# A change to a kernel

A Trainium2 kernel in raw Bass. Each change is traced through the code before it is run; then its result is given, and at the end why.

## The inputs

The reference program's inputs, by name, type and shape:

~~~text
x: float32 [16, 64, 128, 128]
L0_conv_weight: float32 [64, 64, 3, 3]
L1_conv_dictionary: float32 [1024, 512]
~~~

## The kernel

This version passes the check below. Parts that the changes do not touch are left out, as marked.

~~~python
import numpy as np
import concourse.bass as bass
from concourse import mybir
from contextlib import ExitStack
F32 = mybir.dt.float32
F16 = mybir.dt.float16
BF16 = mybir.dt.bfloat16
U32 = mybir.dt.uint32
ALU = mybir.AluOpType
ACT = mybir.ActivationFunctionType
AX = mybir.AxisListType
P = 128
CIN = 64
W = 128
PAIRS = 64
# ... lines 16 to 19 left out
ATOMS = 512
NA = ATOMS // P
KMAX = 5
T = 4
GROUPS = 2
TILES = T * GROUPS
# ... lines 26 to 31 stand in the diff
SLOTS = GROUPS * KMAX * T
GN_EPS = 1e-5
# ... lines 34 to 66 stand in the diff
    ctx = ExitStack()
    with ctx:
        def sb(name, shape, dt=F32):
            return ctx.enter_context(nc.sbuf_tensor(name, shape, dt))
        def sem(name):
            return ctx.enter_context(nc.semaphore(name))
        xa = [sb(f"xa{n}", [P, PAIRS + 2, W]) for n in range(2)]
        xn = sb("xn", [P, XN_RING, CP + 1, W + 2])
        z = sb("z", [P, 2, 2, PATCH, P])
        dn = sb("dn", [P, ND, ATOMS])
# ... lines 77 to 80 left out
        hot = sb("hot", [P, T, ATOMS], BF16)
        mask = sb("mask", [P, T, ATOMS], F16)
        ce = sb("ce", [P, KMAX, ATOMS])
        ct = sb("ct", [P, NA, T * P])
        junk = sb("junk", [P, 4, ATOMS], BF16)
        count = sb("count", [P, ATOMS], F16)
        ident = sb("ident", [P, P])
        avg = sb("avg", [P, P])
        top8 = sb("top8", [P, T, 8])
        idx8 = sb("idx8", [P, T, 8], U32)
        which = sb("which", [P, GROUPS, KMAX, T])
        hsel = sb("hsel", [P, GROUPS, KMAX, T])
        v = sb("v", [P, GROUPS, KMAX, KMAX, T])
        rd = sb("rd", [P, GROUPS, KMAX, T])
        nl = sb("nl", [P, GROUPS, KMAX, KMAX, T])
        na = sb("na", [P, GROUPS, KMAX, T])
        sq = sb("sq", [P, KMAX, T])
# ... lines 98 to 106 stand in the diff
        gen_ps = [ctx.enter_context(nc.psum_tensor(f"gen_ps{n}", [P, ATOMS], F32)) for n in range(2)]
        ct_ps = ctx.enter_context(nc.psum_tensor("ct_ps", [P, NA, P], F32))
        score = [ctx.enter_context(nc.psum_tensor(f"score{n}", [P, ATOMS], F32)) for n in range(2)]
        st_ps = ctx.enter_context(nc.psum_tensor("st_ps", [P, ATOMS], F32))
        setup(nc, ctx, sem, w_taps, atoms, ident_in, avg_in, gram, dn, dt_, wc, h, u, count, ident, avg,
              rd, gen_ps, ct_ps, st_ps)
        x_loaded = [sem(f"x_loaded{q}") for q in range(QUARTERS)]
        x_edge = [sem(f"x_edge{n}") for n in range(2)]
        vector_passed = sem("vector_passed")
# ... lines 116 to 122 stand in the diff
        xn_ready = sem("xn_ready")
        conv_done = sem("conv_done")
        x1_ready = sem("x1_ready")
        x1_stats = sem("x1_stats")
# ... lines 127 to 129 left out
        h_updated = sem("h_updated")
        h_masked = sem("h_masked")
        score_ready = sem("score_ready")
        top_found = sem("top_found")
# ... lines 134 to 142 stand in the diff
        ce_turned = sem("ce_turned")
        ct_ready = sem("ct_ready")
        recon_done = sem("recon_done")
# ... lines 146 to 163 stand in the diff
            if loop:
                return True, True, True
            return i < images, 1 <= i <= images, i >= 2
        block = ctx.enter_context(nc.Block())
        @block.sync
        def _(sp):
            for q in range(QUARTERS):
                loaded(sp, q, 0, 0)
            sp.wait_ge(x_edge[0], 16)
            for q in range(QUARTERS // 2):
                sp.wait_ge(x_loaded[q], 16)
                loaded(sp, q, 1, 1)
            def stop_until(sem_, value):
                sp.wait_ge(sem_, value)
                sp.sem_inc(sync_passed, 1)
            def period(i, par, loop=False):
                own, b, p = parts(i, loop)
# ... lines 181 to 187 stand in the diff
                        if p:
                            stop_until(out_stored[q], at(i, 16, -16))
                        elif i == 1:
                            stop_until(x_loaded[q], 16)
                            if q == QUARTERS - 1:
                                stop_until(x_edge[1], 16)
                        if not (isinstance(i, int) and i == 0):
                            loaded(sp, q, i, par)
# ... lines 196 to 202 stand in the diff
                            stop_until(out_stored[q], at(i, 16, 0))
                            loaded(sp, q, i + 1, 1 - par)
# ... lines 205 to 251 stand in the diff
                    act.wait_ge(gn_step, at(img, 2 * GN_STEPS, 2 * GN_STEPS))
                    if not (isinstance(img, int) and img == 0 and t < 2):
                        act.wait_ge(corr_done, at(img, TILES, t - 1))
                    for ph in range(2):
                        rows = xa[q][:, 1 + t * TP + ph:1 + (t + 1) * TP:2, :]
                        last = act.activation(z[:, t % 2, ph].rearrange("p j (h w) -> p h w j", h=TP // 2),
                                              rows.rearrange("p h (w j) -> p h w j", j=PATCH), ACT.Identity,
                                              scale=fac[q][:, 1, 0:1], bias=fac[q][:, 1, 1:2])
                    last.then_inc(z_ready, 1)
                elif kind == "h":
                    t, = a
                    img = i - 1 if t >= T else i
                    act.wait_ge(corr_done, at(img, TILES, t + 1))
                    if not (isinstance(img, int) and img == 0):
                        act.wait_ge(picked, at(img, GROUPS * PICKS, (t // T + 1) * PICKS - GROUPS * PICKS))
                    act.activation(h[:, t, :], gen_ps[t % 2][:], ACT.Copy).then_inc(h_ready, 1)
                elif kind == "xn":
                    c, = a
                    if c == 0:
                        act.wait_ge(gn_step, at(i, 2 * GN_STEPS, GN_STEPS))
                        for n in range(2):
                            act.wait_ge(x_edge[n], at(i, 16, 16))
                    if not (isinstance(i, int) and i == 0 and c < XN_RING):
                        act.wait_ge(conv_done, at(i, CHUNKS, c - XN_RING + 1))
                    for tau in range(2):
                        src = 1 - tau
                        ps_, pd = slice(64 * src, 64 * src + 64), slice(64 * tau, 64 * tau + 64)
                        rows = slice(c * CP + tau, c * CP + tau + CP + 1)
                        sc, bi = fac[par][ps_, 0, 0:1], fac[par][ps_, 0, 1:2]
                        act.activation(xn[pd, c % XN_RING, :, 1:W + 1], xa[par][ps_, rows, :], ACT.Identity,
                                       scale=sc, bias=bi)
                        for to, of in ((0, W - 1), (W + 1, 0)):
# ... lines 284 to 295 stand in the diff
                    if b:
                        if k > 0:
                            act.wait_ge(h_masked, at(img, LATER, (g * (KMAX - 1) + k - 1) * T + t + 1))
                        else:
                            act.wait_ge(h_ready, at(img, TILES, g * T + t + 1))
                        if not (isinstance(img, int) and img == 0 and s < 2):
# ... lines 302 to 354 stand in the diff
                        .rearrange("p h (w j) -> p j h w", j=PATCH)[:, pj]
# ... lines 356 to 378 stand in the diff
                else:
                    stop_until(gn_root, at(i, 2, n + 1))
                    dve.reciprocal(gsc[:, 5:6], gsc[:, 4:5]).then_inc(gn_step, 1)
                    after(6)
                    dve.tensor_tensor(gsc[:, 6:7], gsc[:, 3:4], gsc[:, 5:6], ALU.mult).then_inc(gn_step, 1)
                    after(7)
                    dve.tensor_scalar(gsc[:, 7:8], gsc[:, 6:7], gsc[:, 4:5], 0.5, ALU.add, ALU.mult)\
                        .then_inc(gn_step, 1)
                    after(8)
                    dve.reciprocal(fac[par][:, n, 0:1], gsc[:, 7:8]).then_inc(gn_step, 1)
                    after(9)
                    dve.tensor_scalar(fac[par][:, n, 1:2], gsc[:, 0:1], -1.0, fac[par][:, n, 0:1], ALU.mult, ALU.mult)\
                        .then_inc(gn_step, 1)
            def pursuit_step(img, g, k, between):
                base = (g * KMAX + k) * T
                later = (g * (KMAX - 1) + k - 1) * T
                picks = g * PICKS + T * sum(1 + j for j in range(k))
                def search(t):
                    n = base + t
                    stop_until(score_ready, at(img, SLOTS, n + 1))
                    dve.max(top8[:, t, :], score[n % 2][:]).then_inc(top_found, 1)
                def locate(t):
                    n = base + t
                    if k:
                        dve.wait_ge(row_loaded[t], at(img, 16 * GROUPS * (KMAX - 1), 16 * (g * (KMAX - 1) + k)))
                    stop_until(top_found, at(img, SLOTS, n + 1))
# ... lines 405 to 419 stand in the diff
                            out=junk[:, n % 4, :], in0=h[:, g * T + t, :] if j < 0 else u[:, t, j, :],
                            in1=hot[:, t, :], scale=1.0, scalar=0.0, op0=ALU.mult, op1=ALU.add,
# ... lines 422 to 430 stand in the diff
                        one_hot(t - 1)
                    locate(t)
                    if t > 0:
                        between(base + t - 1)
                        pick(t - 1)
                one_hot(T - 1)
# ... lines 437 to 483 stand in the diff
                done = g * ALG + (1 if k == 0 else 6 * k)
                dve.wait_ge(alg_step, at(img, GROUPS * ALG, done))
                for j in range(k):
                    for t in range(T):
                        if j == 0:
                            dve.wait_ge(row_loaded[t], at(img, 16 * GROUPS * (KMAX - 1), 16 * (g * (KMAX - 1) + k + 1)))
                        else:
                            dve.wait_ge(row_step, at(img, GROUPS * ROWS, rows + (j - 1) * T + t + 1))
                        dve.scalar_tensor_tensor(u[:, t, k, :], u[:, t, j, :], nl[:, g, k, j, t:t + 1], u[:, t, k, :],
                                                 ALU.mult, ALU.add).then_inc(row_step, 1)
                for t in range(T):
                    if k == 0:
                        dve.wait_ge(row_loaded[t], at(img, 16 * GROUPS * (KMAX - 1), 16 * (g * (KMAX - 1) + 1)))
                    else:
                        dve.wait_ge(row_step, at(img, GROUPS * ROWS, rows + (k - 1) * T + t + 1))
                    hh = h[:, g * T + t, :]
# ... lines 500 to 510 stand in the diff
                            for t in range(T):
# ... lines 512 to 525 stand in the diff
            def turn(img, g):
                for t in range(T):
                    n = g * T + t
                    for j in range(KMAX):
                        pe.wait_ge(ce_ready, at(img, TILES * KMAX, n * KMAX + j + 1))
                        if j == 0 and not (isinstance(img, int) and img == 0 and n == 0):
                            pe.wait_ge(ct_ready, at(img, TILES, n))
                        for a in range(NA):
                            last = pe.matmul(ct_ps[:, a, :], ce[:, j, a * P:(a + 1) * P], ident[:], is_transpose=True,
                                             start=(j == 0 and a == 0), stop=(j == KMAX - 1), skip_group_check=True)
                        last.then_inc(ce_turned, 1)
            def recon(img, g):
                for d in range(ND):
                    if d == 0:
                        pe.wait_ge(ct_ready, at(img, TILES, (g + 1) * T))
                    if d < 2:
                        after = img + 1 if g else img
                        pe.wait_ge(h_ready, at(after, TILES, (T if g else TILES) - 1 + d)
                                   if not (isinstance(after, int) and after >= images) else at(images - 1, TILES, TILES))
                    else:
                        pe.wait_ge(recon_added, at(img, GROUPS * ND, g * ND + d - 1))
# ... lines 547 to 549 left out
            def correlate(img, half):
                for t in range(half * T, half * T + T):
                    pe.wait_ge(z_ready, at(img, TILES, t + 1))
                    if t % T >= 2:
                        pe.wait_ge(h_ready, at(img, TILES, t - 1))
                    elif not (isinstance(img, int) and img == 0):
                        pe.wait_ge(recon_added, at(img, GROUPS * ND, (1 + half) * ND - GROUPS * ND - 1 + t % T))
                    elif half:
                        pe.wait_ge(h_ready, t - 1)
                    for d in range(ND):
                        last = pe.matmul(gen_ps[t % 2][:], z[:, t % 2, d // PATCH, d % PATCH, :], dn[:, d, :],
                                         start=(d == 0), stop=(d == ND - 1))
# ... lines 562 to 568 stand in the diff
                for c in range(CHUNKS):
                    pe.wait_ge(xn_ready, at(i, CHUNKS, c + 1))
                    if not (isinstance(i, int) and i == 0 and c < 2):
                        pe.wait_ge(x1_ready, at(i, CHUNKS, c - 1))
                    for m in range(2 * TAPS):
                        rows, tap = divmod(m, TAPS)
                        last = pe.matmul(conv_ps[c % 2][:], wc[:, m, :], xn[:, c % XN_RING, rows:rows + CP, tap:tap + W],
                                         start=(m == 0), stop=(m == 2 * TAPS - 1))
                    last.then_inc(conv_done, 1)
# ... lines 578 to 583 stand in the diff
                if own:
                    average(i, 0)
                    convolve(i)
                if b:
                    turn(i - 1, 0)
                if own:
                    average(i, 1)
                if b:
# ... lines 592 to 599 stand in the diff
    atoms_in = sem("atoms_in")
# ... lines 601 to 615 left out
    with nc.Block() as block:
        @block.sync
        def _(sp):
            sp.dma_start(dn[:], atoms).then_inc(atoms_in, 16)
            sp.dma_start(ident[:], ident_in).then_inc(consts_in, 16)
            sp.dma_start(avg[:], avg_in).then_inc(consts_in, 16)
            sp.wait_ge(cleared, 1)
# ... lines 623 to 629 left out
            sp.wait_ge(taps_in, 16 * 6)
            for a in range(NA):
                sp.wait_ge(gram_copied, 2 * a + 2)
                sp.dma_start(gram[a * P:(a + 1) * P, :], u[:, a, 0, :]).then_inc(gram_out, 16)
            sp.wait_ge(gram_out, 16 * NA)
        @block.gpsimd
        def _(pool):
# ... lines 637 to 640 left out
        def _(act):
            act.wait_ge(atoms_in, 16)
            for d in range(ND):
                act.activation(u[:, d // 2, d % 2, :], dn[:, d, :], ACT.Square).then_inc(squared, 1)
            act.wait_ge(summed, 1)
            act.activation(h[:, 0, :], st_ps[:], ACT.Sqrt).then_inc(rooted, 1)
            for n in range(2 * NA):
                act.wait_ge(turned, n + 1)
                a, half = divmod(n, 2)
                act.activation(dt_[:, a, half * 4:half * 4 + 4, :], ct_ps[:], ACT.Copy).then_inc(turned_copied, 1)
        @block.vector
        def _(dve):
# ... lines 653 to 658 left out
            dve.reciprocal(h[:, 2, :], h[:, 1, :]).then_inc(inverse, 1)
# ... lines 660 to 678 left out
        def _(pe):
# ... lines 680 to 721 left out
~~~

## The check

Each version is built for the chip and then run in the instruction-level simulator with its race detector on. The run must end, and the outputs must be finite and agree with the reference within bounds. A version can fail by a data race, a semaphore race, a deadlock, NaN or inf, wrong values, a read of memory that it has not written, or a refusal by the build. The simulator fills memory that was never written with NaN and refuses most reads of bytes that still belong to an earlier tile. The race detector takes semaphore waits and drains, with what follows from them, as order. Queue order serves between TensorE's matmuls and transposes, except in the row-tile case below; on another engine it does not order a compute instruction's write after an earlier compute instruction's read, whatever the distance. It also counts as data races, when nothing orders them, two engines on one PSUM bank and 32-partition quadrant, reads included; two matmuls from different row tiles of one tiling mode into one bank and quadrant; and two Pool instructions in which different Q7 cores both read or both write the same 16 partitions, the cores being counted from each operand's start partition. A wait on an engine's compute instruction covers its earlier compute instructions. Most reads of SBUF or PSUM bytes last written under another tensor's name are refused, padding included.

## Change 1, to the kernel above

~~~diff
--- before.py
+++ after.py
@@ -26,6 +26,8 @@
 TP = PAIRS // TILES
 CP = 4
 CHUNKS = PAIRS // CP
+SP = 8
+SUMS = 2 * (PAIRS // SP) + 2
 QUARTERS = 4
 QP = PAIRS // QUARTERS
 XN_RING = 4
@@ -34,33 +36,56 @@
 NORM_EPS = 1e-10
 DIAG_EPS = 1e-5
 GN_STEPS = 10
-PICKS = T * sum(1 + k for k in range(KMAX))
+PICKS = T * (sum(1 + k for k in range(KMAX - 1)) + 1)
 ROWS = T * sum(range(KMAX - 1))
-ALG = 1 + 6 * (KMAX - 1) - 1 + 1 + 2 * (KMAX - 1)
+ALG = 1 + 6 * (KMAX - 2) - 1
+SOLVE = 6 + 1 + 2 * (KMAX - 1)
 VECTOR_PLAN = {
-    1: [("ra", 1, 0), ("xs", 0)], 2: [("xs", 1), ("ra", 1, 1)], 3: [("ra", 1, 2), ("ra", 1, 3)],
-    4: [("ra", 1, 4), ("ra", 1, 5)], 5: [("ra", 1, 6)], 6: [("ra", 1, 7)],
-    9: [("xs", 2)], 10: [("xs", 3), ("gn", 0, 0)], 11: [("gn", 0, 1), ("gn", 0, 2)],
-    13: [("ca", 0), ("ca", 1)], 14: [("ca", 2), ("ca", 3)], 15: [("ca", 4)], 16: [("ca", 5), ("ca", 6)],
-    17: [("ca", 7), ("ca", 8)], 18: [("ca", 9)], 19: [("ca", 10)], 21: [("ca", 11)],
-    22: [("ca", 12)], 23: [("ca", 13)], 24: [("ca", 14)],
-    25: [("ca", 15), ("ce", 0, 0), ("zs",), ("gn", 1, 0)], 26: [("ce", 0, 1), ("ce", 0, 2)],
+    0: [("co", 1), ("ce", 1, 0), ("ce", 1, 1)], 1: [("ce", 1, 2)],
+    2: [("ce", 1, 3), ("ra", 1, 0), ("ra", 1, 1)], 3: [("ra", 1, 2)], 4: [("ra", 1, 3), ("ra", 1, 4)],
+    5: [("ra", 1, 5), ("ra", 1, 6)], 6: [("ra", 1, 7)], 11: [("gn", 0, 1), ("gn", 0, 2)],
+    13: [("ca", 0), ("ca", 1)], 14: [("ca", 2), ("ca", 3), ("zs", 0), ("zs", 1)], 15: [("ca", 4), ("zs", 2)],
+    16: [("ca", 5), ("ca", 6), ("zs", 3), ("zs", 4)], 17: [("ca", 7), ("ca", 8), ("zs", 5), ("zs", 6)],
+    18: [("ca", 9), ("zs", 7), ("zs", 8)], 19: [("ca", 10), ("zs", 9)], 21: [("ca", 11), ("zs", 10), ("co", 0)],
+    22: [("ca", 12), ("zs", 11)], 23: [("ca", 13), ("zs", 12)], 24: [("ca", 14), ("zs", 13)],
+    25: [("ca", 15), ("zs", 14), ("ce", 0, 0), ("zs", 15), ("gn", 1, 0)], 26: [("ce", 0, 1), ("ce", 0, 2)],
     27: [("ce", 0, 3), ("gn", 1, 1)], 28: [("gn", 1, 2)], 29: [("ra", 0, 0)], 30: [("ra", 0, 1), ("ra", 0, 2)],
     31: [("ra", 0, 3)], 32: [("ra", 0, 4), ("ra", 0, 5)], 33: [("ra", 0, 6)], 34: [("ra", 0, 7)],
 }
+POOL_PLAN = {
+    0: [("vp", 1, 3)], 16: [("vp", 0, 0)], 17: [("vp", 0, 1)], 18: [("vp", 0, 2)], 19: [("vp", 0, 3)],
+    37: [("vp", 1, 0)], 38: [("vp", 1, 1)], 39: [("vp", 1, 2)],
+}
 SCALAR_PLAN = {
-    0: [("ct", 1, 2)], 1: [("ct", 1, 3)],
-    3: [("z", 4)], 4: [("z", 5)], 7: [("h", 4), ("z", 6)], 8: [("h", 5), ("z", 7)], 9: [("h", 6)], 10: [("h", 7)],
-    11: [("rt", 0)], 12: [("xn", 0), ("xn", 1), ("xn", 2)], 13: [("xn", 3), ("xn", 4)], 14: [("xn", 5), ("xn", 6)],
-    15: [("xn", 7)], 16: [("xn", 8), ("xn", 9)], 17: [("xn", 10)], 18: [("xn", 11), ("xn", 12)],
-    20: [("xn", 13)], 22: [("xn", 14)], 23: [("xn", 15)],
-    26: [("ct", 0, 0)], 27: [("ct", 0, 1), ("ct", 0, 2)], 28: [("ct", 0, 3), ("rt", 1)],
-    30: [("z", 0)], 31: [("z", 1)], 35: [("h", 0), ("z", 2)], 36: [("h", 1), ("z", 3)],
-    37: [("h", 2)], 38: [("h", 3)],
+    0: [("vs", 1, 2), ("vs", 1, 3)], 1: [("sm", 0), ("ct", 1, 0)], 2: [("ct", 1, 1), ("ct", 1, 2)],
+    3: [("ct", 1, 3), ("z", 4)], 4: [("z", 5), ("sm", 1)], 5: [("sm", 2)], 6: [("sm", 3), ("me",), ("sv", 0)],
+    7: [("h", 4), ("z", 6), ("sv", 1)], 8: [("h", 5), ("z", 7), ("sv", 2)], 9: [("h", 6), ("sv", 3), ("va",)],
+    10: [("h", 7)], 11: [("rt", 0)], 12: [("xn", 0), ("xn", 1), ("xn", 2)], 13: [("xn", 3), ("xn", 4)],
+    14: [("xn", 5), ("xn", 6)], 15: [("xn", 7)], 16: [("xn", 8), ("xn", 9)], 17: [("vs", 0, 0), ("xn", 10)],
+    18: [("vs", 0, 1), ("xn", 11), ("xn", 12)], 19: [("vs", 0, 2)], 20: [("xn", 13), ("vs", 0, 3)],
+    22: [("xn", 14)], 23: [("xn", 15)], 26: [("ct", 0, 0)], 27: [("ct", 0, 1), ("ct", 0, 2)],
+    28: [("ct", 0, 3), ("rt", 1)], 30: [("z", 0)], 31: [("z", 1)], 35: [("h", 0), ("z", 2)],
+    36: [("h", 1), ("z", 3)], 37: [("h", 2)], 38: [("h", 3), ("vs", 1, 0)], 39: [("vs", 1, 1)],
 }
-OWN = ("xs", "ca", "zs", "gn", "xn", "rt")
+OWN = ("sm", "me", "sv", "va", "ca", "zs", "gn", "xn", "rt")
+def lag(what, s):
+    kind, n = what[0], what[-1]
+    if kind in OWN or (kind in "zh" and n < T):
+        return 0
+    return 2 if kind not in "zh" and what[1] == 1 and s < SLOTS // 2 else 1
+class Image:
+    def __init__(self, turn, n):
+        self.turn, self.n = turn, n
+    def __sub__(self, less):
+        return Image(self.turn, self.n - less)
+    def __add__(self, more):
+        return Image(self.turn, self.n + more)
+def number(image):
+    return image if isinstance(image, int) else image.turn * 2 + image.n
 def at(image, per_image, n):
-    return image * per_image + n
+    if isinstance(image, int):
+        return image * per_image + n
+    return image.turn * (2 * per_image) + (image.n * per_image + n)
 def preact_conv_pursuit(nc, x, w_taps, atoms, ident_in, avg_in, out):
     images = x.shape[0]
     gram = nc.dram_tensor("gram_rows", (ATOMS, ATOMS), F32).ap()
@@ -98,9 +123,15 @@
         ss = sb("ss", [P, T])
         dd = sb("dd", [P, T])
         xc = sb("xc", [P, GROUPS, KMAX, T])
+        sq_last = sb("sq_last", [P, KMAX - 1, T])
+        ss_last = sb("ss_last", [P, T])
+        dd_last = sb("dd_last", [P, T])
         tmp = sb("tmp", [P, KMAX, T])
-        bn = [sb(f"bn{n}", [P, CHUNKS, 6]) for n in range(2)]
-        mv = sb("mv", [P, 2])
+        bn = sb("bn", [P, CHUNKS, 6])
+        mv = sb("mv", [P, 2, 2])
+        minus_mean = sb("minus_mean", [P, 1])
+        sums = sb("sums", [P, 2, PAIRS // SP])
+        junk_sums = sb("junk_sums", [P, SP, W], BF16)
         gsc = sb("gsc", [P, 8])
         fac = [sb(f"fac{n}", [P, 2, 2]) for n in range(2)]
         conv_ps = [ctx.enter_context(nc.psum_tensor(f"conv_ps{n}", [P, CP, W], F32)) for n in range(2)]
@@ -116,7 +147,7 @@
         pool_passed = sem("pool_passed")
         sync_passed = sem("sync_passed")
         out_stored = [sem(f"out_stored{q}") for q in range(QUARTERS)]
-        x_stats = sem("x_stats")
+        x_sums = sem("x_sums")
         gn_step = sem("gn_step")
         gn_sum = sem("gn_sum")
         gn_root = sem("gn_root")
@@ -134,9 +165,13 @@
         atom_found = sem("atom_found")
         which_ready = sem("which_ready")
         hot_ready = sem("hot_ready")
+        mask_started = sem("mask_started")
         mask_ready = sem("mask_ready")
         picked = sem("picked")
         alg_step = sem("alg_step")
+        v_product = sem("v_product")
+        v_summed = sem("v_summed")
+        solve_step = sem("solve_step")
         row_step = sem("row_step")
         row_loaded = [sem(f"row_loaded{t}") for t in range(T)]
         ce_ready = sem("ce_ready")
@@ -146,18 +181,18 @@
         recon_added = sem("recon_added")
         LATER = SLOTS - GROUPS * T
         def loaded(eng, q, image, par):
-            eng.dma_start(xa[par][:, 1 + q * QP:1 + (q + 1) * QP, :], x[image][:, q * QP:(q + 1) * QP, :])\
+            eng.dma_start(xa[par][:, 1 + q * QP:1 + (q + 1) * QP, :], x[number(image)][:, q * QP:(q + 1) * QP, :])\
                 .then_inc(x_loaded[q], 16)
             if q == 0:
-                eng.dma_start(xa[par][:, PAIRS + 1, :], x[image][:, 0, :]).then_inc(x_edge[0], 16)
+                eng.dma_start(xa[par][:, PAIRS + 1, :], x[number(image)][:, 0, :]).then_inc(x_edge[0], 16)
             if q == QUARTERS - 1:
-                eng.dma_start(xa[par][:, 0, :], x[image][:, PAIRS - 1, :]).then_inc(x_edge[1], 16)
+                eng.dma_start(xa[par][:, 0, :], x[number(image)][:, PAIRS - 1, :]).then_inc(x_edge[1], 16)
         def periods(eng, period):
             period(0, 0)
             period(1, 1)
             with eng.Fori(0, (images - 2) // 2) as j:
-                period(j * 2 + 2, 0, True)
-                period(j * 2 + 3, 1, True)
+                period(Image(j, 2), 0, True)
+                period(Image(j, 3), 1, True)
             period(images, 0)
             period(images + 1, 1)
         def parts(i, loop):
@@ -181,7 +216,7 @@
                 if p:
                     stop_until(recon_added, at(i, 2 * ND, -2 * ND))
                     for q in (2, 3):
-                        sp.dma_start(out[i - 2][:, q * QP:(q + 1) * QP, :], xa[par][:, 1 + q * QP:1 + (q + 1) * QP, :])\
+                        sp.dma_start(out[number(i - 2)][:, q * QP:(q + 1) * QP, :], xa[par][:, 1 + q * QP:1 + (q + 1) * QP, :])\
                             .then_inc(out_stored[q], 16)
                 if own:
                     for q in (2, 3):
@@ -196,7 +231,7 @@
                 if b:
                     stop_until(recon_added, at(i, 2 * ND, -ND))
                     for q in (0, 1):
-                        sp.dma_start(out[i - 1][:, q * QP:(q + 1) * QP, :],
+                        sp.dma_start(out[number(i - 1)][:, q * QP:(q + 1) * QP, :],
                                      xa[1 - par][:, 1 + q * QP:1 + (q + 1) * QP, :]).then_inc(out_stored[q], 16)
                     if loop or i + 1 < images:
                         for q in (0, 1):
@@ -205,47 +240,72 @@
             period(0, 0)
             period(1, 1)
             with sp.Fori(0, (images - 4) // 2) as j:
-                period(j * 2 + 2, 0, True)
-                period(j * 2 + 3, 1, True)
+                period(Image(j, 2), 0, True)
+                period(Image(j, 3), 1, True)
             for i in range(images - 2, images + 2):
                 period(i, i % 2)
             for q in range(QUARTERS):
                 sp.wait_ge(out_stored[q], 16 * images)
         @block.gpsimd
         def _(pool):
+            def stop_until(sem_, value):
+                pool.wait_ge(sem_, value)
+                pool.sem_inc(pool_passed, 1)
+            def extra(what, i, par, back):
+                kind, *a = what
+                if kind == "vp":
+                    g, t = a
+                    pool.wait_ge(hot_ready, at(i - back, SLOTS, (g * KMAX + KMAX - 1) * T + t + 1))
+                    for j in range(KMAX - 1):
+                        pool.tensor_tensor(u[:, t, j, :], u[:, t, j, :], hot[:, t, :], ALU.mult).then_inc(v_product, 1)
             def period(i, par, loop=False):
-                _, b, _ = parts(i, loop)
-                if not b:
-                    return
+                here = own, b, p = parts(i, loop)
                 img = i - 1
                 for g in range(GROUPS):
                     for k in range(KMAX):
+                        for t in range(T if b and k > 0 else 0):
+                            n = (g * (KMAX - 1) + k - 1) * T + t
+                            pool.wait_ge(h_updated, at(img, LATER, n + 1))
+                            if k > 1:
+                                pool.wait_ge(mask_ready, at(img, TILES * (KMAX - 2),
+                                                            (g * (KMAX - 2) + k - 2) * T + t + 1))
+                            pool.tensor_tensor(h[:, g * T + t, :], h[:, g * T + t, :], mask[:, t, :], ALU.mult)\
+                                .then_inc(h_masked, 1)
                         for t in range(T):
-                            if k > 0:
-                                n = (g * (KMAX - 1) + k - 1) * T + t
-                                pool.wait_ge(h_updated, at(img, LATER, n + 1))
-                                pool.tensor_tensor(h[:, g * T + t, :], h[:, g * T + t, :], mask[:, t, :], ALU.mult)\
-                                    .then_inc(h_masked, 1)
-                        for t in range(T if k < KMAX - 1 else 0):
                             n = (g * KMAX + k) * T + t
-                            pool.wait_ge(atom_found, at(img, SLOTS, n + 1))
-                            pool.sem_inc(pool_passed, 1)
-                            pool.indirect_dma_start(u[:, t, k, :], None, gram,
-                                                    bass.IndirectOffsetOnAxis(ap=idx8[:, t, 0:1], axis=0))\
-                                .then_inc(row_loaded[t], 16)
+                            if b and k < KMAX - 1:
+                                stop_until(atom_found, at(img, SLOTS, n + 1))
+                                if k == 0 and not (isinstance(img, int) and img == 0 and g == 0):
+                                    stop_until(v_summed, at(img, TILES * (KMAX - 1), (g * T + t + 1 - T) * (KMAX - 1)))
+                                pool.indirect_dma_start(u[:, t, k, :], None, gram,
+                                                        bass.IndirectOffsetOnAxis(ap=idx8[:, t, 0:1], axis=0))\
+                                    .then_inc(row_loaded[t], 16)
+                            if b and 0 < k < KMAX - 1:
+                                pool.wait_ge(hot_ready, at(img, SLOTS, n + 1))
+                                pool.tensor_tensor(mask[:, t, :], mask[:, t, :], hot[:, t, :], ALU.subtract)\
+                                    .then_inc(mask_ready, 1)
+                            for what in POOL_PLAN.get(n, ()):
+                                if here[lag(what, n)]:
+                                    extra(what, i, par, lag(what, n))
             periods(pool, period)
         @block.scalar
         def _(act):
-            def extra(what, i, par):
+            def extra(what, i, par, back):
                 kind, *a = what
                 if kind == "ct":
                     g, t = a
-                    img = i - 2 if g and t >= 2 else i - 1
+                    img = i - back
                     n = g * T + t
                     act.wait_ge(ce_turned, at(img, TILES * KMAX, (n + 1) * KMAX))
                     if not (isinstance(img, int) and img == 0 and g == 0):
                         act.wait_ge(recon_done, at(img, GROUPS * ND, g * ND))
                     act.activation(ct[:, :, t * P:(t + 1) * P], ct_ps[:], ACT.Copy).then_inc(ct_ready, 1)
+                elif kind == "vs":
+                    g, t = a
+                    for j in range(KMAX - 1):
+                        act.wait_ge(v_product, at(i - back, TILES * (KMAX - 1), (g * T + t) * (KMAX - 1) + j + 1))
+                        act.activation(u[:, t, j, :], u[:, t, j, :], ACT.Copy,
+                                       accum_out=v[:, g, KMAX - 1, j, t:t + 1]).then_inc(v_summed, 1)
                 elif kind == "z":
                     t, = a
                     img, q = (i - 1, 1 - par) if t >= T else (i, par)
@@ -284,12 +344,35 @@
                             last = act.activation(xn[pd, c % XN_RING, :, to:to + 1],
                                                   xa[par][ps_, rows, of:of + 1], ACT.Identity, scale=sc, bias=bi)
                     last.then_inc(xn_ready, 1)
+                elif kind in ("sm", "sv"):
+                    q, = a
+                    sweep = kind == "sv"
+                    act.wait_ge(x_loaded[q], at(i, 16, 16))
+                    for n in range(q * QP // SP, (q + 1) * QP // SP):
+                        m = sweep * (PAIRS // SP + 2) + n
+                        if m or not isinstance(i, int) or i:
+                            act.wait_ge(x_sums, at(i, SUMS, m))
+                        act.activation(junk_sums[:], xa[par][:, 1 + n * SP:1 + (n + 1) * SP, :],
+                                       ACT.Square if sweep else ACT.Identity,
+                                       bias=minus_mean[:, 0:1] if sweep else 0.0,
+                                       accum_out=sums[:, sweep, n:n + 1]).then_inc(x_sums, 1)
+                elif kind == "me":
+                    n = PAIRS // SP
+                    for dst, scale in ((minus_mean[:, 0:1], -1.0 / (PAIRS * W)), (mv[:, 0, 0:1], 1.0 / (PAIRS * W))):
+                        act.wait_ge(x_sums, at(i, SUMS, n))
+                        act.activation(junk_sums[:, 0, 0:PAIRS // SP], sums[:, 0, :], ACT.Identity, scale=scale,
+                                       accum_out=dst).then_inc(x_sums, 1)
+                        n += 1
+                elif kind == "va":
+                    act.wait_ge(x_sums, at(i, SUMS, SUMS - 1))
+                    act.activation(junk_sums[:, 0, 0:PAIRS // SP], sums[:, 1, :], ACT.Identity, scale=1.0 / (PAIRS * W),
+                                   accum_out=mv[:, 0, 1:2]).then_inc(gn_step, 1)
                 elif kind == "rt":
                     n, = a
                     act.wait_ge(gn_step, at(i, 2 * GN_STEPS, n * GN_STEPS + 5))
                     act.activation(gsc[:, 4:5], gsc[:, 3:4], ACT.Sqrt).then_inc(gn_root, 1)
             def period(i, par, loop=False):
-                own, b, p = parts(i, loop)
+                here = own, b, p = parts(i, loop)
                 img = i - 1
                 for s in range(SLOTS):
                     g, k, t = s // (KMAX * T), s // T % KMAX, s % T
@@ -302,53 +385,25 @@
                             act.wait_ge(atom_found, at(img, SLOTS, s - 1))
                         act.activation(score[s % 2][:], h[:, g * T + t, :], ACT.Abs).then_inc(score_ready, 1)
                     for what in SCALAR_PLAN.get(s, ()):
-                        first = what[0] in OWN or (what[0] in "zh" and what[1] < T)
-                        second = what[0] in "zh" and what[1] >= T or what[0] == "ct" and what[1] == 0
-                        if own if first else b if second else p:
-                            extra(what, i, par)
-                if b:
-                    for t in (0, 1):
-                        extra(("ct", 1, t), i, par)
+                        if here[lag(what, s)]:
+                            extra(what, i, par, lag(what, s))
             periods(act, period)
         @block.vector
         def _(dve):
             def stop_until(sem_, value):
                 dve.wait_ge(sem_, value)
                 dve.sem_inc(vector_passed, 1)
-            def extra(what, i, par):
+            def extra(what, i, par, back):
                 kind, *a = what
-                if kind == "xs":
-                    q, = a
-                    dve.wait_ge(x_loaded[q], at(i, 16, 16))
-                    for c in range(q * CHUNKS // QUARTERS, (q + 1) * CHUNKS // QUARTERS):
-                        dve.bn_stats(bn[0][:, c, :], xa[par][:, 1 + c * CP:1 + (c + 1) * CP, :]).then_inc(x_stats, 1)
-                elif kind == "ca":
+                if kind == "ca":
                     c, = a
                     dve.wait_ge(conv_done, at(i, CHUNKS, c + 1))
                     dve.wait_ge(xn_ready, at(i, CHUNKS, min(c + 2, CHUNKS)))
                     dst = xa[par][:, 1 + c * CP:1 + (c + 1) * CP, :]
                     dve.tensor_tensor(dst, conv_ps[c % 2][:], dst, ALU.add).then_inc(x1_ready, 1)
-                    if c > 0:
-                        x1_stat(i, par, c - 1)
-                elif kind == "zs":
-                    x1_stat(i, par, CHUNKS - 1)
-                elif kind == "gn":
-                    gn_part(i, par, *a)
-                elif kind == "ce":
-                    g, t = a
-                    img = i - 1
-                    n = g * T + t
-                    for j in range(KMAX):
-                        if t == 0 and j == 0:
-                            dve.wait_ge(which_ready, at(img, GROUPS * KMAX, (g + 1) * KMAX))
-                            dve.wait_ge(alg_step, at(img, GROUPS * ALG, (g + 1) * ALG))
-                        if not (isinstance(img, int) and img == 0 and n == 0):
-                            dve.wait_ge(ce_turned, at(img, TILES * KMAX, (n - 1) * KMAX + j + 1))
-                        dve.tensor_scalar(ce[:, j, :], count[:], which[:, g, j, t:t + 1], xc[:, g, j, t:t + 1],
-                                          ALU.is_equal, ALU.mult).then_inc(ce_ready, 1)
                 elif kind == "ra":
                     g, d = a
-                    img, q = (i - 2, par) if g else (i - 1, 1 - par)
+                    img, q = i - back, par if back == 2 else 1 - par
                     ph, pj = divmod(d, PATCH)
                     half = PAIRS // GROUPS
                     dst = xa[q][:, 1 + g * half + ph:1 + (g + 1) * half:2, :]\
@@ -356,23 +411,41 @@
                     dve.wait_ge(recon_done, at(img, GROUPS * ND, g * ND + d + 1))
                     dve.tensor_tensor(dst, gen_ps[d % 2][:].rearrange("p (h w) -> p h w", h=half // 2), dst, ALU.add)\
                         .then_inc(recon_added, 1)
+                elif kind == "zs":
+                    x1_stat(i, par, *a)
+                elif kind == "gn":
+                    gn_part(i, par, *a)
+                elif kind == "co":
+                    coefficients(i - back, *a)
+                elif kind == "ce":
+                    g, t = a
+                    img = i - back
+                    n = g * T + t
+                    for j in range(KMAX):
+                        if t == 0 and j == 0:
+                            dve.wait_ge(which_ready, at(img, GROUPS * KMAX, (g + 1) * KMAX))
+                            dve.wait_ge(solve_step, at(img, GROUPS * SOLVE, (g + 1) * SOLVE))
+                        if not (isinstance(img, int) and img == 0 and n == 0):
+                            dve.wait_ge(ce_turned, at(img, TILES * KMAX, (n - 1) * KMAX + j + 1))
+                        dve.tensor_scalar(ce[:, j, :], count[:], which[:, g, j, t:t + 1], xc[:, g, j, t:t + 1],
+                                          ALU.is_equal, ALU.mult).then_inc(ce_ready, 1)
             def x1_stat(i, par, c):
                 stop_until(x1_ready, at(i, CHUNKS, c + 1))
-                dve.bn_stats(bn[1][:, c, :], xa[par][:, 1 + c * CP:1 + (c + 1) * CP, :]).then_inc(x1_stats, 1)
+                dve.bn_stats(bn[:, c, :], xa[par][:, 1 + c * CP:1 + (c + 1) * CP, :]).then_inc(x1_stats, 1)
             def gn_part(i, par, n, part):
                 base = n * GN_STEPS
                 def after(step):
                     dve.wait_ge(gn_step, at(i, 2 * GN_STEPS, base + step))
                 if part == 0:
-                    stop_until(x1_stats if n else x_stats, at(i, CHUNKS, CHUNKS))
-                    dve.bn_aggr(mv[:], bn[n][:].rearrange("p c s -> p (c s)")).then_inc(gn_step, 1)
+                    stop_until(x1_stats, at(i, CHUNKS, CHUNKS))
+                    dve.bn_aggr(mv[:, 1, :], bn[:].rearrange("p c s -> p (c s)")).then_inc(gn_step, 1)
                 elif part == 1:
                     dve.wait_ge(gn_sum, at(i, 4, 2 * n + 1))
                     dve.tensor_copy(gsc[:, 0:1], st_ps[:, 0:1]).then_inc(gn_step, 1)
                     after(2)
-                    dve.tensor_tensor(gsc[:, 1:2], mv[:, 0:1], gsc[:, 0:1], ALU.subtract).then_inc(gn_step, 1)
+                    dve.tensor_tensor(gsc[:, 1:2], mv[:, n, 0:1], gsc[:, 0:1], ALU.subtract).then_inc(gn_step, 1)
                     after(3)
-                    dve.scalar_tensor_tensor(gsc[:, 2:3], gsc[:, 1:2], gsc[:, 1:2], mv[:, 1:2], ALU.mult, ALU.add)\
+                    dve.scalar_tensor_tensor(gsc[:, 2:3], gsc[:, 1:2], gsc[:, 1:2], mv[:, n, 1:2], ALU.mult, ALU.add)\
                         .then_inc(gn_step, 1)
                     dve.wait_ge(gn_sum, at(i, 4, 2 * n + 2))
                     dve.tensor_scalar(gsc[:, 3:4], st_ps[:, 1:2], GN_EPS, None, ALU.add).then_inc(gn_step, 1)
@@ -405,15 +478,18 @@
                     dve.max_index(idx8[:, t, :], top8[:, t, :], score[n % 2][:]).then_inc(atom_found, 1)
                 def one_hot(t):
                     dve.wait_ge(atom_found, at(img, SLOTS, base + t + 1))
+                    if k == 0 and not (isinstance(img, int) and img == 0 and g == 0):
+                        dve.wait_ge(v_product, at(img, TILES * (KMAX - 1), (g * T + t + 1 - T) * (KMAX - 1)))
                     dve.tensor_scalar(hot[:, t, :], count[:], idx8[:, t, 0:1], None, ALU.is_equal)\
                         .then_inc(hot_ready, 1)
                     if k == 0:
                         dve.tensor_scalar(mask[:, t, :], count[:], idx8[:, t, 0:1], None, ALU.not_equal)\
-                            .then_inc(mask_ready, 1)
+                            .then_inc(mask_started, 1)
                 def pick(t):
-                    n = picks + t * (k + 1)
+                    count_here = k + 1 if k < KMAX - 1 else 1
+                    n = picks + t * count_here
                     dve.wait_ge(hot_ready, at(img, SLOTS, base + t + 1))
-                    for j in range(-1, k):
+                    for j in range(-1, count_here - 1):
                         if not (isinstance(img, int) and img == 0 and n < 4):
                             dve.wait_ge(picked, at(img, GROUPS * PICKS, n - 3))
                         dve.tensor_tensor_reduce(
@@ -422,9 +498,6 @@
                             accum_out=hsel[:, g, k, t:t + 1] if j < 0 else v[:, g, k, j, t:t + 1])\
                             .then_inc(picked, 1)
                         n += 1
-                    if 0 < k < KMAX - 1:
-                        dve.tensor_tensor(mask[:, t, :], mask[:, t, :], hot[:, t, :], ALU.subtract)\
-                            .then_inc(mask_ready, 1)
                 for t in range(T):
                     search(t)
                     if t > 0:
@@ -437,47 +510,54 @@
                 dve.tensor_copy(which[:, g, k, :], idx8[:, :, 0]).then_inc(which_ready, 1)
                 between(base + T - 1)
                 pick(T - 1)
+            def factor_row(g, k, wait, step, n, squares, total, pivot):
+                wait(n)
+                dve.scalar_tensor_tensor(nl[:, g, k, 0:k, :], v[:, g, k, 0:k, :], -1.0, rd[:, g, 0:k, :],
+                                         ALU.mult, ALU.mult).then_inc(step, 1)
+                wait(n + 1)
+                dst = squares[:, 0:k, :] if k > 1 else total[:].rearrange("p (a t) -> p a t", a=1)
+                dve.tensor_tensor(dst, nl[:, g, k, 0:k, :], v[:, g, k, 0:k, :], ALU.mult).then_inc(step, 1)
+                n += 2
+                wait(n)
+                if k > 1:
+                    dve.tensor_reduce(total[:], squares[:, 0:k, :].rearrange("p j t -> p t j"), axis=AX.X, op=ALU.add)\
+                        .then_inc(step, 1)
+                    n += 1
+                    wait(n)
+                dve.tensor_scalar(pivot[:], total[:], 1.0, DIAG_EPS, ALU.add, ALU.max).then_inc(step, 1)
+                wait(n + 1)
+                dve.reciprocal(rd[:, g, k, :], pivot[:]).then_inc(step, 1)
+                wait(n + 2)
+                dve.scalar_tensor_tensor(na[:, g, k, :], hsel[:, g, k, :], -1.0, rd[:, g, k, :], ALU.mult, ALU.mult)\
+                    .then_inc(step, 1)
             def algebra(img, g, k):
-                n = g * ALG + (1 + 6 * (k - 1) - 1 if k > 1 else k)
-                def after(step):
-                    dve.wait_ge(alg_step, at(img, GROUPS * ALG, step))
                 dve.wait_ge(picked, at(img, GROUPS * PICKS, g * PICKS + T * sum(1 + j for j in range(k + 1))))
                 if k == 0:
                     dve.tensor_scalar(na[:, g, 0, :], hsel[:, g, 0, :], -1.0, None, ALU.mult).then_inc(alg_step, 1)
                     return
-                after(n)
-                dve.scalar_tensor_tensor(nl[:, g, k, 0:k, :], v[:, g, k, 0:k, :], -1.0, rd[:, g, 0:k, :],
-                                         ALU.mult, ALU.mult).then_inc(alg_step, 1)
-                after(n + 1)
-                dst = sq[:, 0:k, :] if k > 1 else ss[:].rearrange("p (a t) -> p a t", a=1)
-                dve.tensor_tensor(dst, nl[:, g, k, 0:k, :], v[:, g, k, 0:k, :], ALU.mult).then_inc(alg_step, 1)
-                n += 2
-                after(n)
-                if k > 1:
-                    dve.tensor_reduce(ss[:], sq[:, 0:k, :].rearrange("p j t -> p t j"), axis=AX.X, op=ALU.add)\
-                        .then_inc(alg_step, 1)
-                    n += 1
-                    after(n)
-                dve.tensor_scalar(dd[:], ss[:], 1.0, DIAG_EPS, ALU.add, ALU.max).then_inc(alg_step, 1)
-                after(n + 1)
-                dve.reciprocal(rd[:, g, k, :], dd[:]).then_inc(alg_step, 1)
-                after(n + 2)
-                dve.scalar_tensor_tensor(na[:, g, k, :], hsel[:, g, k, :], -1.0, rd[:, g, k, :], ALU.mult, ALU.mult)\
-                    .then_inc(alg_step, 1)
+                def wait(n):
+                    dve.wait_ge(alg_step, at(img, GROUPS * ALG, n))
+                factor_row(g, k, wait, alg_step, g * ALG + (1 + 6 * (k - 1) - 1 if k > 1 else 1), sq, ss, dd)
             def coefficients(img, g):
-                n = (g + 1) * ALG - 1 - 2 * (KMAX - 1)
-                def after(step):
-                    dve.wait_ge(alg_step, at(img, GROUPS * ALG, step))
-                after(n)
-                dve.tensor_scalar(xc[:, g], na[:, g], -1.0, None, ALU.mult).then_inc(alg_step, 1)
+                n = g * SOLVE
+                def wait(n):
+                    dve.wait_ge(solve_step, at(img, GROUPS * SOLVE, n))
+                dve.wait_ge(alg_step, at(img, GROUPS * ALG, (g + 1) * ALG))
+                dve.wait_ge(picked, at(img, GROUPS * PICKS, (g + 1) * PICKS))
+                stop_until(v_summed, at(img, TILES * (KMAX - 1), (g + 1) * T * (KMAX - 1)))
+                factor_row(g, KMAX - 1, wait if g else lambda n: wait(n) if n else None, solve_step, n,
+                           sq_last, ss_last, dd_last)
+                n += 6
+                wait(n)
+                dve.tensor_scalar(xc[:, g], na[:, g], -1.0, None, ALU.mult).then_inc(solve_step, 1)
                 n += 1
                 for k in range(KMAX - 1, 0, -1):
-                    after(n)
+                    wait(n)
                     dve.tensor_tensor(tmp[:, 0:k, :], nl[:, g, k, 0:k, :],
-                                      xc[:, g, k:k + 1, :].to_broadcast([P, k, T]), ALU.mult).then_inc(alg_step, 1)
-                    after(n + 1)
+                                      xc[:, g, k:k + 1, :].to_broadcast([P, k, T]), ALU.mult).then_inc(solve_step, 1)
+                    wait(n + 1)
                     dve.tensor_tensor(xc[:, g, 0:k, :], xc[:, g, 0:k, :], tmp[:, 0:k, :], ALU.add)\
-                        .then_inc(alg_step, 1)
+                        .then_inc(solve_step, 1)
                     n += 2
             def project(img, g, k):
                 rows = g * ROWS + T * sum(range(k))
@@ -500,11 +580,11 @@
                     dve.scalar_tensor_tensor(hh, u[:, t, k, :], na[:, g, k, t:t + 1], hh, ALU.mult, ALU.add)\
                         .then_inc(h_updated, 1)
             def period(i, par, loop=False):
-                own, b, p = parts(i, loop)
+                here = own, b, p = parts(i, loop)
                 def between(s):
                     for what in VECTOR_PLAN.get(s, ()):
-                        if own if what[0] in OWN else b if what[1] == 0 else p:
-                            extra(what, i, par)
+                        if here[lag(what, s)]:
+                            extra(what, i, par, lag(what, s))
                 for g in range(GROUPS):
                     for k in range(KMAX):
                         if not b:
@@ -512,14 +592,9 @@
                                 between((g * KMAX + k) * T + t)
                             continue
                         pursuit_step(i - 1, g, k, between)
-                        algebra(i - 1, g, k)
                         if k < KMAX - 1:
+                            algebra(i - 1, g, k)
                             project(i - 1, g, k)
-                    if b:
-                        coefficients(i - 1, g)
-                if b:
-                    for t in range(T):
-                        extra(("ce", 1, t), i, par)
             periods(dve, period)
         @block.tensor
         def _(pe):
@@ -562,7 +637,7 @@
                     last.then_inc(corr_done, 1)
             def average(i, n):
                 pe.wait_ge(gn_step, at(i, 2 * GN_STEPS, n * GN_STEPS + 1))
-                pe.matmul(st_ps[:, 0:1], avg[:], mv[:, 0:1], start=True, stop=True).then_inc(gn_sum, 1)
+                pe.matmul(st_ps[:, 0:1], avg[:], mv[:, n, 0:1], start=True, stop=True).then_inc(gn_sum, 1)
                 pe.wait_ge(gn_step, at(i, 2 * GN_STEPS, n * GN_STEPS + 4))
                 pe.matmul(st_ps[:, 1:2], avg[:], gsc[:, 2:3], start=True, stop=True).then_inc(gn_sum, 1)
             def convolve(i):
@@ -578,6 +653,7 @@
             def period(i, par, loop=False):
                 own, b, p = parts(i, loop)
                 if p:
+                    turn(i - 2, 1)
                     recon(i - 2, 1)
                 if b:
                     correlate(i - 1, 1)
@@ -592,8 +668,6 @@
                     recon(i - 1, 0)
                 if own:
                     correlate(i, 0)
-                if b:
-                    turn(i - 1, 1)
             periods(pe, period)
 def setup(nc, ctx, sem, w_taps, atoms, ident_in, avg_in, gram, dn, dt_, wc, h, u, count, ident, avg,
           rd, gen_ps, ct_ps, st_ps):
~~~

### Trace

1. The diff, hunk by hunk.
 - Constants: SP=8, SUMS=2*8+2=18, PICKS=4*(10+1)=44, ALG=18, SOLVE=15. The vector and scalar plans are re-dealt, POOL_PLAN is new, and `lag`, `Image`, `number` and a new `at` appear.
 - Buffers: `sq_last`, `ss_last`, `dd_last`, `minus_mean`, `sums`, `junk_sums`; one `bn`; `mv` becomes [P,2,2].
 - Semaphores: `x_sums` for `x_stats`; `mask_started`, `v_product`, `v_summed`, `solve_step`.
 - Sync: `number(...)` for DRAM indices, and `Image` in the loops.
 - Pool: masks, row DMAs, mask subtraction and `vp` products into `u`.
 - Scalar: `vs` sums into `v`; `sm`, `me`, `sv`, `va` give the first norm's statistics.
 - Vector: `xs` goes, `co` and `ce` move into the plan, and the last row's factorisation goes to `coefficients`.
 - Tensor: `average` reads `mv[:, n, 0:1]`; `turn(i - 2, 1)` moves to the period's start.

2. Counts. Does PICKS fit? Picks for k=0..3 number 1,2,3,4 per tile, and k=4 gives one, so 11*4=44. The base for k=4 is 40 and its last n is 43. ALG: 1+5+6+6=18; for k=3 the start is 1+12-1=12, ending at 18. SOLVE: six factor steps, one negation, eight solve steps, 15. `mask_ready` gets 3*4 per group, 24 per image = TILES*(KMAX-2). These all agree.

3. `hot` after the removed `algebra(4)`. That call held a wait on `picked`. Does group 1's `one_hot(0)` overwrite `hot` under group 0's pick? It waits `atom_found` for its own slot, base+1=21. That `max_index` is issued after all of group 0's picks, and a wait on an engine's compute instruction covers its earlier compute instructions. The pool reader is covered by `v_product` at (4+0+1-4)*4=4. Closed by those two waits.

4. The mask on Pool. Subtraction at k=1 waits `hot_ready`; the product into `h` at k=2 waits `mask_ready` for (k-2)*T+t+1. Vector's next `hot[:, t]` write follows `score_ready`, which follows `h_masked`, which follows `mask_ready`. The first `mask` is written by vector before `h_updated`, on which Pool waits at k=1. Closed.

5. `u`, `vp` and `vs`. Pool slot 16 waits `hot_ready` 17 and multiplies four rows, giving `v_product` 1..4. Vector's last use of these rows, in `project(3)`, precedes `one_hot`, so that wait covers it. Scalar slot 17 issues score 17 first, then waits `v_product` 1..4. Vector's `one_hot` for slot 16 follows `search` 17, so there is no cycle. The row DMA of group 1 waits `v_summed` 4. At the period edge, `vp(1,3)` at Pool slot 0 needs `atom_found` 1, which needs score 0; scalar issues score 0 before `vs(1,3)`. `co(1)` runs in `between(0)`, after score 1, so `v_summed` 32 can be met.

6. The scalar statistics, image 0. `sm` does n=0..7 with m=0..7, each waiting `x_sums` >= m. `me` waits 8, then 9, so the count becomes 10. `sv` uses `m = sweep * (PAIRS // SP + 2) + n`, 10..17. The final one, n=7, waits 17, writes `sums[:, 1, 7:8]` and `junk_sums[:]`, and raises `x_sums` from 17 to 18.
 Slot 9 is `[("h", 6), ("sv", 3), ("va",)]`, so `va` is the very next activation. Its wait is `act.wait_ge(x_sums, at(i, SUMS, SUMS - 1))`, that is, 17. Does 17 include the last `sv`? No: 17 is the count which that `sv` itself waited for. `va` itself increments only `gn_step`, so SUMS=18 has no nineteenth instruction that would make 17 mean all eight sweeps.

7. What the missing unit exposes. `va` reads `sums[:, 1, :]`, all eight columns, while the write of column 7 has no wait behind it. It also writes `junk_sums[:, 0, 0:8]`, which the same `sv` writes. Could ACT queue order serve? The check grants it between TensorE's matmuls and transposes, the row-tile case apart, but not between these two ACT instructions. The Trainium skill's VectorE page says a ScalarE accumulator output used as the next operation's scale was read stale without a semaphore, so strict FIFO issue does not make the accumulator visible. No other wait stands between the two. This is a read after write, unordered on every schedule, already in period 0, because `va` is an OWN item and `own` holds there.

8. The remaining statistics. `average(i, 0)` waits `gn_step` 1, which `va` raises; the vector's steps follow through `gn_sum`, so the two incrementing engines are ordered. `minus_mean` is complete at `x_sums` 10, which the first `sv` waits for. These close.

9. The new scalar placement with p true, i=2. Slot 5 holds `("sm", 2)`, waiting `x_loaded[2]` >= 48. Sync loads image 2's quarter 2 after `stop_until(recon_added, at(i, 2 * ND, -2 * ND))`, which means all of image 0, and after its store. The last additions are `("ra", 1, 7)` in `between(6)`, after `locate` of slot 7. That needs scores 6 and 7, which scalar issues after slot 5's plan. Is there any path round? Vector's `between(5)`, with `("ra", 1, 5)`, already needs score 6. Scalar waits for sync, sync for vector, and vector for scalar: a cycle. The earlier plan had `xs` 2 at slot 9, past `ra` 7. Sync's `range(images - 2, images + 2)` and halved loop point to at least four images, so period 2 has both `own` and `p`.

10. Other moves. `turn(i - 2, 1)` first on the tensor queue: `ce(1,0..3)` come at vector slots 0 to 2 and `ct(1,0..3)` at scalar slots 1 to 3. `ce(1,2)` needs `ct(1,0)`, issued before score 2; `ce(1,3)` needs `ct(1,1)`, issued before score 3. No further cycle there. Added SBUF is about 2 KiB for `junk_sums` plus small tiles, with one `bn` removed; growth is small.

11. Weighing. Two faults stand. The cycle of step 9 is certain but cannot arise before period 2. The unordered accumulator read of step 7 is met in period 0, at scalar slot 9, and holds for any timing. With the race detector on during the run, the race should be reported first: `va` against the last `sv` on `sums` (and `junk_sums`). A hang is the second possibility, should races be reported only for a run that ends.

Verdict before the run: it fails with a data race (chance of passing: 3 in 100).

### Result

The version failed with a data race.

~~~text
RaceCondition: Single-core race (core 0)
READ(sums) without proper synchronization with prior op WRITE(sums) which is Activation instruction #35, but this READ is only synchronized with Activation instructions through #34.
Prior Instruction I-2344 : ACT Activation wait:S[x_sums]>=17 out=[dt.bfloat16@junk_sums_set:[[1024, 128], [1, 1024]], dt.float32@sums_set+15:[[16, 128], [1, 1]]] in=[dt.float32@xa0_set+7296:[[8448, 128], [1, 1024]], dt.float32@minus_mean_set:[[1, 128], [1, 1]], 1, 0] func=ActivationFunctionType.Square  update:S[x_sums]++1
Current Instruction I-2346 : ACT Activation wait:S[x_sums]>=17 out=[dt.bfloat16@junk_sums_set:[[1024, 128], [1, 8]], dt.float32@mv_set+1:[[4, 128], [1, 1]]] in=[dt.float32@sums_set+8:[[16, 128], [1, 8]], 0, 0.0001220703125, 0] func=ActivationFunctionType.Identity  update:S[gn_step]++1
~~~

## Trying a fix

Steps 6 and 7 found it: I-2346 is `va` reading `sums`, I-2344 the last `sv`; both wait for 17, so only activation #34 is covered, not #35. The wait must be `SUMS`, 18. Step 9's cycle, still unreached, is mended by moving `sm` 2 to slot 7.

~~~diff
--- before.py
+++ after.py
@@ -59,7 +59,8 @@
 SCALAR_PLAN = {
     0: [("vs", 1, 2), ("vs", 1, 3)], 1: [("sm", 0), ("ct", 1, 0)], 2: [("ct", 1, 1), ("ct", 1, 2)],
-    3: [("ct", 1, 3), ("z", 4)], 4: [("z", 5), ("sm", 1)], 5: [("sm", 2)], 6: [("sm", 3), ("me",), ("sv", 0)],
-    7: [("h", 4), ("z", 6), ("sv", 1)], 8: [("h", 5), ("z", 7), ("sv", 2)], 9: [("h", 6), ("sv", 3), ("va",)],
-    10: [("h", 7)], 11: [("rt", 0)], 12: [("xn", 0), ("xn", 1), ("xn", 2)], 13: [("xn", 3), ("xn", 4)],
+    3: [("ct", 1, 3), ("z", 4)], 4: [("z", 5), ("sm", 1)],
+    7: [("h", 4), ("z", 6), ("sm", 2)], 8: [("h", 5), ("z", 7), ("sm", 3), ("me",)],
+    9: [("h", 6), ("sv", 0), ("sv", 1)], 10: [("h", 7), ("sv", 2), ("sv", 3), ("va",)],
+    11: [("rt", 0)], 12: [("xn", 0), ("xn", 1), ("xn", 2)], 13: [("xn", 3), ("xn", 4)],
     14: [("xn", 5), ("xn", 6)], 15: [("xn", 7)], 16: [("xn", 8), ("xn", 9)], 17: [("vs", 0, 0), ("xn", 10)],
     18: [("vs", 0, 1), ("xn", 11), ("xn", 12)], 19: [("vs", 0, 2)], 20: [("xn", 13), ("vs", 0, 3)],
@@ -365,5 +366,5 @@
                         n += 1
                 elif kind == "va":
-                    act.wait_ge(x_sums, at(i, SUMS, SUMS - 1))
+                    act.wait_ge(x_sums, at(i, SUMS, SUMS))
                     act.activation(junk_sums[:, 0, 0:PAIRS // SP], sums[:, 1, :], ACT.Identity, scale=1.0 / (PAIRS * W),
                                    accum_out=mv[:, 0, 1:2]).then_inc(gn_step, 1)
~~~

Eight `sm`, two `me` and eight `sv` make 18, so `va` can be released and follows every sweep. Score 7 now precedes `sm` 2, so `("ra", 1, 7)`, the store and the load can finish. `va` in slot 10 still precedes `rt` 0. No count or buffer grows. The risk is another race or semaphore fault in later periods that the early stop hid; passing is more likely than not. Chance of passing: 77 in 100.

The patched version passed the check.

The run confirms the wait for `SUMS` and the new `SCALAR_PLAN` together; neither hunk was run alone, and the patched version was not run on a chip. The wait adds only the missing order, and the plan change cures a cycle that no run displayed. Sweeps and `va` keep their place on scalar but give up some earlier slots: `va` moves from slot 9 to 10. No other printed place needs the same mend.

## Why change 1 failed

The deciding rule is the check's: queue order serves between TensorE's matmuls and transposes, the row-tile case apart, but not between compute instructions on another engine, so a compute instruction on ACT that reads what an earlier one wrote needs a wait or a drain that puts it after the last writer. The wait for 17 leaves that writer's own increment out. Before the change the vector's `bn_aggr` waited `at(i, CHUNKS, CHUNKS)` on `x_stats`, the full count.

A chip is likely harmed too. The Trainium skill's VectorE page reports a ScalarE accumulator output read stale, without a semaphore, as the next operation's `scale`. Here the accumulator output is the next activation's tensor input, so the harm on a chip is inferred from that measurement.

For the cycle the rule is that an engine's queue is in order: a wait must not stand before an instruction on which its own release depends. Before the change `("xs", 2)` stood in the vector's plan at slot 9, after `("ra", 1, 7)` at slot 6.

The trace in hindsight. Steps 6 and 7 hold: step 6 decided it by recounting `x_sums`, and step 7 named both tensors that the pair shares; the message's race line names only `sums`.

Step 9's cycle recounts correctly from the code, but the failing run stopped before it could show it, so no run displayed that hang. The patched version does not have it: `("sm", 2)` stands at slot 7, after score 7 is issued. That period 2 has both `own` and `p` rests on reading the number of images from sync's loop.

To carry over. When a semaphore counts a chain of writes, compare a reader's wait with the count after the increment of the last write that it reads, not with the count that this write itself waited for.
